# A change to a kernel

A Trainium2 kernel in raw Bass. Each change is traced through the code before it is run; then its result is given, and at the end why.

## The inputs

The reference program's inputs, by name, type and shape:

~~~text
x: float32 [1354, 256]
adj: float32 [1354, 1354]
L0_gnn_Wq: float32 [256, 256]
L0_gnn_bq: float32 [256]
L0_gnn_Wk: float32 [256, 256]
L0_gnn_bk: float32 [256]
L0_gnn_Wv: float32 [256, 256]
L0_gnn_bv: float32 [256]
L1_gnn_W_sa: float32 [256, 256]
L1_gnn_a_sa: float32 [1, 512]
L1_gnn_W_gcnb: float32 [256, 256]
L1_gnn_b_gcnb: float32 [256]
L1_gnn_Wa: float32 [1, 512]
L1_gnn_ba: float32 [1]
L1_gnn_Wb: float32 [1, 512]
L1_gnn_bb: float32 [1]
L2_gnn_W: float32 [256, 256]
L2_gnn_b: float32 [256]
L3_gnn_W: float32 [256, 256]
L3_gnn_U: float32 [256, 256]
~~~

## The kernel

This version passes the check below. Parts that the changes do not touch are left out, as marked.

~~~python
from contextlib import ExitStack
import concourse.bass as bass
from concourse import mybir
ALU = mybir.AluOpType
ACT = mybir.ActivationFunctionType
F32 = mybir.dt.float32
F32R = mybir.dt.float32r
AX_X = mybir.AxisListType.X
P = 128
N = 1354
D = 256
C = D // P
NB = -(-N // P)
NP = NB * P
LAST = N - (NB - 1) * P
W = D + 2
WA = D + 4
BANK = 512
SCORE_CHUNKS = [(0, 452), (452, 452), (904, N - 904)]
PAIRS = (NB + 1) // 2
XB = 3
PER_BANK = 4
P_CHUNKS = [(b * BANK, min((b + 1) * BANK, N)) for b in range(XB)]
# ... lines 24 to 29 stand in the diff
    with ExitStack() as ctx:
        def sb(name, shape, dt=F32):
            return ctx.enter_context(nc.sbuf_tensor(name, shape, dt))
        def ps(name, shape):
            return ctx.enter_context(nc.psum_tensor(name, shape, F32))
        def sem(name):
            return ctx.enter_context(nc.semaphore(name))
        def f(ap):
            return ap.bitcast(F32)
        def tiles(ap):
            return ap.rearrange("p (t m) -> p t m", m=P)
        x_sb = sb("x_sb", [P, NB, D])
        adjT_sb = sb("adjT_sb", [P, NB, NB * P])
        hT_hi = sb("hT_hi", [P, NB * W], F32R)
        hT_lo = sb("hT_lo", [P, NB * W], F32R)
        v_hi = sb("v_hi", [P, NB, W], F32R)
        v_lo = sb("v_lo", [P, NB, W], F32R)
        wa_hi = sb("wa_hi", [P, C, WA], F32R)
        wa_lo = sb("wa_lo", [P, C, WA], F32R)
        wb_hi = sb("wb_hi", [P, C, W], F32R)
        wb_lo = sb("wb_lo", [P, C, W], F32R)
        wl_hi = sb("wl_hi", [P, C, P], F32R)
        wl_lo = sb("wl_lo", [P, C, P], F32R)
        wv_sb = sb("wv_sb", [P, C, W])
# ... lines 54 to 59 stand in the diff
        cols_sb = sb("cols_sb", [P, 6, C])
        wlr = sb("wlr", [P, C, 2])
        bqk = sb("bqk", [P, C])
        bqc = sb("bqc", [P, 1])
        bq_rep = sb("bq_rep", [P, C, P])
        ident = sb("ident", [P, P])
        a_buf = [sb(f"a_buf{u}", [P, NP]) for u in range(2)]
        m_buf = [sb(f"m_buf{u}", [P, NP], F32R) for u in range(2)]
        s_buf = sb("s_buf", [P, NP])
        p_buf = sb("p_buf", [P, NP])
# ... lines 70 to 77 left out
        vb_buf = sb("vb_buf", [P, 2, D])
        stats = sb("stats", [P, 6])
# ... lines 80 to 83 left out
        mr_all = sb("mr_all", [P, NB, 2])
        right_all = sb("right_all", [P, NB])
        ext_all = sb("ext_all", [P, NB, 2])
        ones = sb("ones", [P, 1])
        r_all = sb("r_all", [P, NB])
# ... lines 89 to 104 left out
        g = [t[:, :].rearrange("p (b w) -> p b w", w=W) for t in (hT_hi, hT_lo)]
        slb = a_buf[0]
        s_pair = [s_buf, a_buf[1]]
        def h_block(i, layer):
# ... lines 109 to 121 stand in the diff
        ps_x = ps("ps_x", [P, XB, BANK])
        ps_o = ps("ps_o", [P, BANK])
        ps_t = ps("ps_t", [P, BANK])
        ps_pair = [ps_o, ps_t]
        ps_xa = [ps_o[:, :], ps_s[:, 0, :]]
        ps_xb = [ps_t[:, :], ps_s[:, 1, :]]
        ps_left = [ps_s[:, 2, :], ps_x[:, 2, :]]
        x_in = [sem(f"x_in{part}") for part in range(len(X_PARTS))]
        w_in, v_in, lw_in, adjT_in = (sem(n) for n in ("w_in", "v_in", "lw_in", "adjT_in"))
        w2_in, w3_in = sem("w2_in"), sem("w3_in")
        adj_in = [sem("adj_in0"), sem("adj_in1")]
        out_sent = sem("out_sent")
# ... lines 134 to 139 stand in the diff
        proj_done, biased = sem("proj_done"), sem("biased")
        vhi_done, vlo_done = sem("vhi_done"), sem("vlo_done")
        t_done, thi_done, tlo_done = sem("t_done"), sem("thi_done"), sem("tlo_done")
        scored, added, maxed, shifted, nb_done = (sem("scored"), sem("added"), sem("maxed"), sem("shifted"),
                                                  sem("nb_done"))
        exp_done, p_done, p_end_done, pt_done = sem("exp_done"), sem("p_done"), sem("p_end_done"), sem("pt_done")
        phi_done, plo_done, agg_done = sem("phi_done"), sem("plo_done"), sem("agg_done")
        hi_used, hi1_used, ahi_used = sem("hi_used"), sem("hi1_used"), sem("ahi_used")
        rinv_done, x_added = sem("rinv_done"), sem("x_added")
        rstd_set = sem("rstd_set")
        bv_added, half_added, summed = sem("bv_added"), sem("half_added"), sem("summed")
        eye_added, mask3_done = sem("eye_added"), sem("mask3_done")
        sums_done, masked_done, leaky_done, exp1_done = (sem("sums_done"), sem("masked_done"), sem("leaky_done"),
                                                         sem("exp1_done"))
        nonzero_done, deg_mm = sem("nonzero_done"), sem("deg_mm")
# ... lines 155 to 167 left out
        def wait(eng, s, value):
            if not (isinstance(value, int) and value <= 0):
                eng.wait_ge(s, value + 1 if any(s is t for t in from_one) else value)
# ... lines 171 to 180 left out
        def products(eng, out_ap, lhs, rhs, first, last, skip=False):
            eng.matmul(out_ap, lhs[0], rhs[0], start=first, stop=False, skip_group_check=skip)
            eng.matmul(out_ap, lhs[0], rhs[1], start=False, stop=False, skip_group_check=skip)
            return eng.matmul(out_ap, lhs[1], rhs[0], start=False, stop=last, skip_group_check=skip)
# ... lines 185 to 202 stand in the diff
                    if not isinstance(i, int) or i >= 2:
                        wait_apart(sp, added, 3 * i - 3)
                        wait_apart(sp, nonzero_done, i - 1)
                elif not isinstance(i, int) or i >= 2:
                    wait(sp, p_done, (XB - 1) * (i - 1))
                    wait_apart(sp, p_end_done, i - 1)
                sp.dma_start(a_buf[u][:, 0:N], adj[bass.ds(i * P, P), :]).then_inc(adj_in[u], 16)
            def adj_last(a):
                if a == 0:
                    wait(sp, added, 3 * (NB - 2))
                    wait(sp, nonzero_done, NB - 2)
                else:
                    wait(sp, p_done, (XB - 1) * (NB - 2))
                    wait(sp, p_end_done, NB - 2)
# ... lines 217 to 230 stand in the diff
            sp.wait_ge(w_lo_set, 5)
            sp.dma_start(w3_sb, w3.rearrange("(c p) n -> p c n", p=P)).then_inc(w3_in, 16)
            sp.wait_ge(exp1_done, NB)
            adj_rows(0, 0, 0, 1)
            adj_rows(1, 1, 0, 1)
            with sp.Fori(1, (NB - 1) // 2, 1) as k:
# ... lines 237 to 239 left out
            def send(i):
                wait(sp, x_added, NB + i + 1)
                sp.dma_start(out[bass.ds(i * P, P), :], x_sb[:, i, :]).then_inc(out_sent, 16)
            with sp.Fori(0, NB - 1, 1) as i:
                send(i)
            wait(sp, x_added, 2 * NB)
# ... lines 246 to 248 left out
        def _(pool):
# ... lines 250 to 263 left out
            for part, (b0, b1) in enumerate(X_PARTS):
                b1 = NB if part == len(X_PARTS) - 1 else b1
                wait(pool, mv_done, b1)
                pool.tensor_scalar(mr_all[:, b0:b1, 1], mr_all[:, b0:b1, 1], EPS, None, ALU.add)
                pool.tensor_scalar(mr_all[:, b0:b1, 0], mr_all[:, b0:b1, 0], -1.0, None,
                                   ALU.mult).then_inc(veps_set, 1)
                pool.wait_ge(veps_set, part + 1)
                pool.tensor_tensor(mr_all[:, b0:b1, 1], mr_all[:, b0:b1, 1], mhalf[:, 0:1].broadcast_to((P, b1 - b0)),
                                   ALU.pow).then_inc(rstd_set, 1)
                pool.wait_ge(rstd_set, part + 1)
                pool.tensor_tensor(mr_all[:, b0:b1, 0], mr_all[:, b0:b1, 0], mr_all[:, b0:b1, 1],
                                   ALU.mult).then_inc(ln_done, b1 - b0)
            def count(i, rows):
                wait(pool, counted, i + 1)
                wait(pool, nonzero_done, i + 1)
                pool.tensor_tensor(cnt[0:rows, 0:N], f(cnt[0:rows, 0:N]), f(m_tmp[0:rows, 0:N]),
                                   ALU.add).then_inc(counted, 1)
# ... lines 281 to 286 stand in the diff
                count(i + 1, P)
                ln(i, NB)
# ... lines 289 to 293 left out
            pool.tensor_scalar(x_sb[:, :, :], x_sb[:, :, :], 0.5, None, ALU.add).then_inc(half_added, 1)
# ... lines 295 to 337 left out
            def times_s(i, u):
                for b, (at, end) in enumerate(P_CHUNKS[:-1]):
                    wait(pool, exp_done, XB * (NB + i) + b + 1)
                    pool.tensor_tensor(p_buf[:, at:end], p_buf[:, at:end], a_buf[u][:, at:end],
                                       ALU.mult).then_inc(p_done, 1)
# ... lines 343 to 350 left out
            pool.tensor_tensor(a_buf[0][:, (NB - 1) * P:N], a_buf[0][:, (NB - 1) * P:N], ident[:, 0:LAST],
                               ALU.add).then_inc(eye_added, 1)
            times_s(NB - 2, 1)
            times_s(NB - 1, 0)
# ... lines 355 to 361 stand in the diff
                if layer in (1, 2) and i >= 3:
                    wait(act, proj_done, layer * NB + i - 2)
                act.activation(h_block(i, layer)[0], ps_x[:, i % 2, 0:D].rearrange("p (c n) -> p c n", c=C),
                               ACT.Relu).then_inc(hhi_done, 1)
            def z(i, layer):
# ... lines 367 to 369 left out
                act.activation(z_buf[:, i % 2, :], x_sb[:, i, :], ACT.Identity, bias=mr_all[:, i, 0:1],
                               scale=mr_all[:, i, 1:2]).then_inc(z_done, 1)
            def project_ahead(layer):
# ... lines 373 to 379 stand in the diff
                else:
                    wait(act, proj_done, layer * NB + i + 1)
# ... lines 382 to 394 stand in the diff
                        values(i - 1, layer)
                    if i + 4 < NB:
                        z(i + 4, layer)
            def t_hi_part(pair, n, a):
                wait(act, t_done, a * PAIRS + pair + 1)
                for c in range(C):
                    src = ps_t[:, c * D:c * D + n]
                    if a == 0:
                        ins = act.activation(t_hi[:, c, 0:n], src, ACT.Identity, bias=bqk[:, c:c + 1])
                    else:
                        ins = act.activation(t_hi[:, c, 0:n], src, ACT.Copy)
                ins.then_inc(thi_done, 1)
            def exp(i, u, a):
                wait(act, nb_done, a * NB + i + 1)
                wait(act, pt_done, XB * (a * NB + i))
                for b, (at, end) in enumerate(P_CHUNKS):
                    act.activation(p_buf[:, at:end], s_buf[:, at:end], ACT.Exp, bias=nb[:, 0:1],
                                   scale=1.0 if a else 2.0, accum_out=rowsum3[:, u, b:b + 1]).then_inc(exp_done, 1)
            def p_hi_part(i, a):
                for b in range(XB):
                    n = min(PER_BANK, NB - PER_BANK * b) * P
                    wait(act, pt_done, XB * (a * NB + i) + b + 1)
                    if b == 0:
# ... lines 418 to 426 stand in the diff
                    exp(i + 1, 1, a)
                    t_hi_part(k + 1, 2 * P, a)
                    p_hi_part(i + 1, a)
                    exp(i + 2, 0, a)
                p_hi_part(NB - 3, a)
                exp(NB - 2, 1, a)
                t_hi_part(PAIRS - 1, P, a)
                p_hi_part(NB - 2, a)
                exp(NB - 1, 0, a)
# ... lines 436 to 455 stand in the diff
                act.activation(at_hi[:, :], adjT_sb[:, i, :], ACT.Copy).then_inc(ahi_done, 1)
            act.wait_ge(adjT_in, 16)
            adj_hi(0)
            project_all(1)
            def exp1(i, u):
# ... lines 461 to 463 left out
                act.activation(pt_hi[:, :], s_pair[u][:, :], ACT.Exp, scale=-1.0 / TINY).then_inc(phi1_done, 1)
                act.activation(p_buf[:, :], s_pair[u][:, :], ACT.Exp, scale=-1.0 / TINY).then_inc(exp1_done, 1)
# ... lines 466 to 492 left out
                step1(2 * k + 1, 1)
                step1(2 * k + 2, 0)
# ... lines 495 to 511 stand in the diff
            def split_w(dst, src, hi, n):
                dve.wait_ge(w_hi_set, n)
                dve.tensor_tensor(dst, src, f(hi), ALU.subtract).then_inc(w_lo_set, 1)
            def ln_stats(i, base):
                wait_apart(dve, mv_done, base + i)
                dve.bn_stats(stats[:, :], x_sb[:, i, :]).then_inc(stats_done, 1)
                wait(dve, ln_done, base + i)
                wait_apart(dve, stats_done, base + i + 1)
                dve.bn_aggr(mv[:, :], stats[:, :]).then_inc(mv_done, 1)
            def h_lo_part(i, layer):
                wait(dve, hhi_done, layer * NB + i + 1)
                hi, lo = h_block(i, layer)
                dve.scalar_tensor_tensor(out=lo, in0=ps_x[:, i % 2, 0:D].rearrange("p (c n) -> p c n", c=C),
                                         scalar=0.0, in1=f(hi), op0=ALU.max, op1=ALU.subtract).then_inc(hlo_done, 1)
            def bias(i):
# ... lines 527 to 558 stand in the diff
                        v_lo_part(i - 1, layer)
                    if i + 2 < NB:
                        h_lo_part(i + 2, layer)
            def t_lo_part(pair, n, a):
                wait(dve, thi_done, a * PAIRS + pair + 1)
                for c in range(C):
                    src = ps_t[:, c * D:c * D + n]
                    if a == 0:
                        ins = dve.scalar_tensor_tensor(out=t_lo[:, c, 0:n], in0=src, scalar=bqk[:, c:c + 1],
                                                       in1=f(t_hi[:, c, 0:n]), op0=ALU.add, op1=ALU.subtract)
                    else:
                        ins = dve.tensor_tensor(t_lo[:, c, 0:n], src, f(t_hi[:, c, 0:n]), ALU.subtract)
                ins.then_inc(tlo_done, 1)
# ... lines 572 to 616 left out
            def add_out(i, u, a):
                wait(dve, exp_done, XB * (a * NB + i) + XB)
                wait(dve, rinv_done, a * NB + i)
                dve.tensor_reduce(rowsum[:, :], rowsum3[:, u, :], AX_X, ALU.add).then_inc(summed, 1)
# ... lines 621 to 625 left out
                dve.scalar_tensor_tensor(out=x_sb[:, i, :], in0=ps_o[:, 0:D], scalar=rinv[:, 0:1], in1=x_sb[:, i, :],
                                         op0=ALU.mult, op1=ALU.add).then_inc(x_added, 1)
# ... lines 628 to 639 stand in the diff
                    i = 2 * k
                    p_lo_part(i, a)
                    add_adj(i + 1, 1, k, a)
                    mask_rows(i + 2, 0, k + 1, a)
                    t_lo_part(k + 1, 2 * P, a)
                    times_s(i + 1, 1, a)
                    add_out(i, 0, a)
                    p_lo_part(i + 1, a)
                    add_adj(i + 2, 0, k + 1, a)
                    mask_rows(i + 3, 1, k + 1, a)
                    times_s(i + 2, 0, a)
                    add_out(i + 1, 1, a)
                p_lo_part(NB - 3, a)
                add_adj(NB - 2, 1, (NB - 2) // 2, a)
                mask_rows(NB - 1, 0, (NB - 1) // 2, a)
                t_lo_part(PAIRS - 1, P, a)
                times_s(NB - 2, 1, a)
                add_out(NB - 3, 0, a)
                p_lo_part(NB - 2, a)
                add_adj(NB - 1, 0, (NB - 1) // 2, a)
                times_s(NB - 1, 0, a)
                add_out(NB - 2, 1, a)
                p_lo_part(NB - 1, a)
                if before_last:
                    before_last()
                add_out(NB - 1, 0, a)
            dve.memset(f(v_hi[:, :, D:D + 1]), 1.0)
            dve.memset(f(v_hi[:, :, D + 1:W]), 0.0)
            dve.memset(f(v_lo[:, :, D:W]), 0.0)
# ... lines 669 to 675 stand in the diff
            dve.tensor_copy(wg_sb[:, :, D + 1:W], cols_sb[:, 4, :].unsqueeze(2))
            dve.tensor_copy(wsa_sb[:, :, D + 1:D + 2], cols_sb[:, 3, :].unsqueeze(2))
# ... lines 678 to 723 stand in the diff
                dve.scalar_tensor_tensor(out=s_pair[u][:, :], in0=adjT_sb[:, i, :], scalar=0.0, in1=s_pair[u][:, :],
                                         op0=ALU.is_equal, op1=ALU.add).then_inc(masked_done, 1)
            def leaky(i, u):
                wait(dve, masked_done, i + 1)
                dve.scalar_tensor_tensor(out=s_pair[u][:, :], in0=s_pair[u][:, :], scalar=0.01, in1=s_pair[u][:, :],
                                         op0=ALU.mult, op1=ALU.max).then_inc(leaky_done, 1)
            def p1_lo(i):
                wait(dve, exp1_done, i + 1)
                wait(dve, xa_done, i)
                dve.tensor_tensor(pt_lo[:, :], p_buf[:, :], f(pt_hi[:, :]), ALU.subtract).then_inc(plo1_done, 1)
            def gates_in(i, u):
# ... lines 735 to 737 left out
                dve.tensor_tensor(zz[:, :], ps_xb[u][:, D:W], ext_all[:, i, :], ALU.add).then_inc(zz_done, 1)
# ... lines 739 to 793 left out
            def mask2(i, u):
                if not isinstance(i, int) or i >= 2:
                    wait(dve, agg2_done, i - 1)
                dve.tensor_scalar(m_buf[u][:, :], adjT_sb[:, i, :], 0.0, None, ALU.not_equal).then_inc(mask2_done, 1)
            def out2(i, u):
                wait(dve, agg2_done, i + 1)
                dve.scalar_tensor_tensor(out=x_sb[:, i, :], in0=ps_pair[u][:, 0:D], scalar=rdeg[:, bass.ds(i, 1)],
                                         in1=x_sb[:, i, :], op0=ALU.mult, op1=ALU.add).then_inc(x2_added, 1)
# ... lines 802 to 808 left out
                    mask2(2 * k + u + 1, 1 - u)
                    out2(2 * k + u, u)
# ... lines 811 to 849 stand in the diff
                if i >= 2:
                    wait(pe, hlo_done, layer * NB + i - 1)
                u = i % 2
                for c in range(C):
# ... lines 854 to 864 stand in the diff
                    wa = wa_hi[:, c, :], wa_lo[:, c, :]
# ... lines 866 to 882 stand in the diff
                for i in range(NB):
# ... lines 884 to 889 stand in the diff
                    for c in range(C):
                        ins = products(pe, ps_t[:, m * D:m * D + n],
                                       (wa_hi[:, c, m * P:(m + 1) * P], wa_lo[:, c, m * P:(m + 1) * P]),
                                       (hT[0][:, c, bass.ds(at, n)], hT[1][:, c, bass.ds(at, n)]), c == 0, c == C - 1)
                ins.then_inc(t_done, 1)
            def score(i, u, pair, a):
                wait(pe, tlo_done, a * PAIRS + pair + 1)
                mine = slice(u * P, (u + 1) * P)
                for n, (at, size) in enumerate(SCORE_CHUNKS):
                    wait(pe, added, 3 * (a * NB + i - 1) + n + 1)
                    for c in range(C):
                        ins = products(pe, ps_s[:, n, 0:size], (t_hi[:, c, mine], t_lo[:, c, mine]),
                                       (hT[0][:, c, at:at + size], hT[1][:, c, at:at + size]), c == 0, c == C - 1)
                    ins.then_inc(scored, 1)
            def transpose_p(i, a):
                for b in range(XB):
# ... lines 906 to 913 left out
                    for t in range(n):
                        j = PER_BANK * b + t
                        ins = pe.transpose(ps_x[:, b, t * P:(t + 1) * P], p_buf[:, j * P:(j + 1) * P], ident[:, :])
                    ins.then_inc(pt_done, 1)
            def weighted(out_ap, p, v, wait_lo, hi_sem):
                for j in range(NB):
                    at = slice(j * P, (j + 1) * P)
                    pe.matmul(out_ap, p[0][:, at], v[0](j), start=(j == 0), stop=False)
                    ins = pe.matmul(out_ap, p[0][:, at], v[1](j), start=False, stop=False)
                ins.then_inc(hi_sem, 1)
                wait_lo()
                for j in range(NB):
                    ins = pe.matmul(out_ap, p[1][:, j * P:(j + 1) * P], v[0](j), start=False, stop=(j == NB - 1))
                return ins
            def aggregate(i, a):
                wait(pe, x_added, a * NB + i)
# ... lines 930 to 940 stand in the diff
                    make_t(k + 1, 2 * P * (k + 1), 2 * P, a)
                    aggregate(i, a)
                    transpose_p(i + 1, a)
                    score(i + 2, 0, k + 1, a)
                    aggregate(i + 1, a)
                    transpose_p(i + 2, a)
                score(NB - 2, 1, PAIRS - 2, a)
                make_t(PAIRS - 1, (NB - 1) * P, P, a)
                aggregate(NB - 3, a)
                transpose_p(NB - 2, a)
                score(NB - 1, 0, PAIRS - 1, a)
# ... lines 952 to 959 stand in the diff
                wait(pe, ahi_done, i + 1)
                if later:
                    wait(pe, t2_done, i - 1)
                    wait(pe, zz_done, 2 * i - 2)
                weighted(ps_xb[u][:, 0:W], (at_hi, at_lo), (lambda j: g[0][:, j, :], lambda j: g[1][:, j, :]),
# ... lines 965 to 968 left out
                weighted(ps_xa[u][:, 0:W], (pt_hi, pt_lo), (lambda j: v_hi[:, j, :], lambda j: v_lo[:, j, :]),
                         lambda: wait(pe, plo1_done, i + 1), hi1_used).then_inc(xa_done, 1)
            wait(pe, vlo_done, 3 * NB)
            aggregate1(0, 0)
            pe.wait_ge(counted, NB + 1)
            for j in range(NB):
                w = min(P, N - j * P)
                ins = pe.matmul(ps_x[0:w, 2, j:j + 1], f(cnt[:, j * P:j * P + w]), ones[:, :], start=True, stop=True)
            ins.then_inc(deg_mm, 1)
# ... lines 978 to 983 left out
            project_all(2, 6)
            def aggregate2(i, u, k):
                wait(pe, mask2_done, i + 1)
                for j in range(NB):
                    for part in (v_hi, v_lo):
                        ins = pe.matmul(ps_pair[u][:, 0:D], m_buf[u][:, j * P:(j + 1) * P], part[:, j, 0:D],
                                        start=(j == 0 and part is v_hi), stop=(j == NB - 1 and part is v_lo))
# ... lines 991 to 997 stand in the diff
    import numpy as _np
    import concourse.bacc as _bacc
# ... lines 1000 to 1026 left out
~~~

## The check

Each version is built for the chip and then run in the instruction-level simulator with its race detector on. The run must end, and the outputs must be finite and agree with the reference within bounds. A version can fail by a data race, a semaphore race, a deadlock, NaN or inf, wrong values, a read of memory that it has not written, or a refusal by the build. The simulator fills memory that was never written with NaN and refuses most reads of bytes that still belong to an earlier tile. The race detector takes semaphore waits and drains, with what follows from them, as order. Queue order serves between TensorE's matmuls and transposes, except in the row-tile case below; on another engine it does not order a compute instruction's write after an earlier compute instruction's read, whatever the distance. It also counts as data races, when nothing orders them, two engines on one PSUM bank and 32-partition quadrant, reads included; two matmuls from different row tiles of one tiling mode into one bank and quadrant; and two Pool instructions in which different Q7 cores both read or both write the same 16 partitions, the cores being counted from each operand's start partition. A wait on an engine's compute instruction covers its earlier compute instructions. Most reads of SBUF or PSUM bytes last written under another tensor's name are refused, padding included.

## Change 1, to the kernel above

~~~diff
--- before.py
+++ after.py
@@ -24,6 +24,7 @@
 X_PARTS = [(0, 3), (3, 7), (7, NB - 1)]
 EPS = 1e-5
 BIG = 3.0e38
+T_STEP = NB - 2
 TINY = 2.0 ** -60
 HALF_SCALE = 0.5 * D ** -0.5
 def graph_layers_kernel(nc, x, adj, adjT, wq, wk, wvT, wsa, wgcn, w2, w3, w3T, u3T, asa, cols, rows, eye, out):
@@ -54,6 +55,7 @@
         wsa_sb = sb("wsa_sb", [P, C, WA])
         wg_sb = sb("wg_sb", [P, C, W])
         gram = sb("gram", [P, C, D])
+        x_stats = sb("x_stats", [P, NB, 6])
         wl_sb = sb("wl_sb", [P, C, P])
         asa_sb = sb("asa_sb", [P, 2, D])
         rows_sb = sb("rows_sb", [P, 3 * D + 2])
@@ -109,13 +111,16 @@
             if layer in (0, 3):
                 return [t[:, :, i * P:(i + 1) * P] for t in hT]
             return [t[:, i % 3, :, :] for t in (h_hi, h_lo)]
+        def v_bank(i, layer):
+            return ps_s[:, i % 2 if layer == 1 else i % 3, :]
         m_tmp, cnt = m_buf
         w2_sb, w3_sb = wv_sb[:, :, 0:D], wg_sb[:, :, 0:D]
         t_hi, t_lo = [h[:, 0:2, :, :].rearrange("p a c n -> p (a c n)").rearrange("p (c n) -> p c n", c=C)
                       for h in (h_hi, h_lo)]
         t1_buf = vb_buf[:, 0, :]
-        wq_sb, wk_sb = [p_buf[:, n * C * D:(n + 1) * C * D].rearrange("p (c n) -> p c n", c=C) for n in range(2)]
-        w3T_sb, u3T_sb = [s_buf[:, n * C * D:(n + 1) * C * D].rearrange("p (c n) -> p c n", c=C) for n in range(2)]
+        wq_sb, wk_sb, w3T_sb, u3T_sb, gq, uw = [
+            adjT_sb[:, n // 2, (n % 2) * C * D:(n % 2 + 1) * C * D].rearrange("p (c n) -> p c n", c=C)
+            for n in range(6)]
         bv_row, b2_row, bg_row, bab = rows_sb[:, 0:D], rows_sb[:, D:2 * D], rows_sb[:, 2 * D:3 * D], rows_sb[:, 3 * D:]
         bq_col, bk_col = cols_sb[:, 0, :], cols_sb[:, 1, :]
         ps_s = ps("ps_s", [P, 3, BANK])
@@ -134,6 +139,7 @@
         passed = sem("passed")
         consts_set, pads_set, ident_in = sem("consts_set"), sem("pads_set"), sem("ident_in")
         prep_mm, prep_cp, prep_v = sem("prep_mm"), sem("prep_cp"), sem("prep_v")
+        cols_in, wv_in, uw_set, gram_set = sem("cols_in"), sem("wv_in"), sem("uw_set"), sem("gram_set")
         w_hi_set, w_lo_set = sem("w_hi_set"), sem("w_lo_set")
         stats_done, mv_done, veps_set, ln_done = sem("stats_done"), sem("mv_done"), sem("veps_set"), sem("ln_done")
         z_done, zt_done, hhi_done, hlo_done = sem("z_done"), sem("zt_done"), sem("hhi_done"), sem("hlo_done")
@@ -185,18 +191,26 @@
         block = ctx.enter_context(nc.Block())
         @block.sync
         def _(sp):
-            for part, (b0, b1) in enumerate(X_PARTS):
+            def weight(dst, src, signal):
+                sp.dma_start(dst, src.rearrange("(c p) n -> p c n", p=P)).then_inc(signal, 16)
+            def x_part(part):
+                b0, b1 = X_PARTS[part]
                 sp.dma_start(x_sb[:, b0:b1, :],
                              x[b0 * P:b1 * P, :].rearrange("(b p) d -> p b d", p=P)).then_inc(x_in[part], 16)
+            sp.dma_start(cols_sb[:, :, :], cols).then_inc(cols_in, 16)
+            x_part(0)
+            weight(wq_sb[:, :, :], wq, w_in)
+            weight(wk_sb[:, :, :], wk, w_in)
+            x_part(1)
+            weight(wv_sb[:, :, 0:D], wvT, wv_in)
+            sp.dma_start(ident[:, :], eye).then_inc(ident_in, 16)
+            x_part(2)
             sp.wait_ge(pads_set, 1)
             sp.dma_start(x_sb[0:LAST, NB - 1, :], x[(NB - 1) * P:N, :]).then_inc(x_in[-1], 16)
-            for dst, src in ((wq_sb, wq), (wk_sb, wk)):
-                sp.dma_start(dst[:, :, :], src.rearrange("(c p) n -> p c n", p=P)).then_inc(w_in, 16)
-            sp.dma_start(wv_sb[:, :, 0:D], wvT.rearrange("(c p) n -> p c n", p=P)).then_inc(w_in, 16)
-            sp.dma_start(cols_sb[:, :, :], cols).then_inc(v_in, 16)
+            weight(w3T_sb[:, :, :], w3T, lw_in)
+            weight(u3T_sb[:, :, :], u3T, lw_in)
             sp.dma_start(rows_sb[:, :], rows.partition_broadcast(P)).then_inc(v_in, 16)
             sp.dma_start(asa_sb[:, :, :], asa.partition_broadcast(P)).then_inc(v_in, 16)
-            sp.dma_start(ident[:, :], eye).then_inc(ident_in, 16)
             def adj_rows(i, u, half, a):
                 base = 6 * a if u == 0 else 5 * a
                 if a == 0:
@@ -217,14 +231,14 @@
                 sp.dma_start(a_buf[0][0:LAST, 0:N], adj[(NB - 1) * P:N, :]).then_inc(adj_in[0], 16)
             adj_rows(0, 0, 0, 0)
             adj_rows(1, 1, 0, 0)
-            for dst, src in ((w3T_sb, w3T), (u3T_sb, u3T)):
-                sp.dma_start(dst[:, :, :], src.rearrange("(c p) n -> p c n", p=P)).then_inc(lw_in, 16)
-            for dst, src in ((wsa_sb, wsa), (wg_sb, wgcn)):
-                sp.dma_start(dst[:, :, 0:D], src.rearrange("(c p) n -> p c n", p=P)).then_inc(lw_in, 16)
+            weight(wsa_sb[:, :, 0:D], wsa, v_in)
+            weight(wg_sb[:, :, 0:D], wgcn, v_in)
             with sp.Fori(1, (NB - 1) // 2, 1) as k:
                 for u in range(2):
                     adj_rows(2 * k + u, u, k, 0)
             adj_last(0)
+            sp.wait_ge(prep_mm, 4)
+            sp.wait_ge(w_lo_set, 2)
             sp.dma_start(adjT_sb[:, :, :], adjT.rearrange("b p n -> p b n")).then_inc(adjT_in, 16)
             sp.wait_ge(w_lo_set, 2)
             sp.dma_start(w2_sb, w2.rearrange("(c p) n -> p c n", p=P)).then_inc(w2_in, 16)
@@ -281,6 +295,7 @@
             pool.memset(f(cnt[:, :]), 0.0).then_inc(counted, 1)
             count(0, P)
             wait(pool, z_done, NB)
+            pool.wait_ge(v_in, 64)
             pool.tensor_tensor(x_sb[:, :, :], x_sb[:, :, :], bv_row.unsqueeze(1).broadcast_to((P, NB, D)),
                                ALU.add).then_inc(bv_added, 1)
             with pool.Fori(0, NB - 2, 1) as i:
@@ -355,7 +370,7 @@
         @block.scalar
         def _(act):
             start_counts(act, th_done, t1_done)
-            def split_w(dst, src, n):
+            def split_w(dst, src):
                 act.activation(dst, src, ACT.Copy).then_inc(w_hi_set, 1)
             def h_hi_part(i, layer):
                 wait(act, zt_done, layer * NB + i + 1)
@@ -373,7 +388,7 @@
                 z(0, layer)
                 z(1, layer)
             def values(i, layer):
-                u = i % 2
+                u, bank = i % 2, v_bank(i, layer)
                 if layer == 2:
                     wait(act, biased, i + 1)
                     act.activation(v_hi[:, i, 0:D], vb_buf[:, u, :], ACT.Copy).then_inc(vhi_done, 1)
@@ -382,13 +397,15 @@
                     if layer == 1:
                         act.activation(slb[:, i * P:(i + 1) * P], ps_left[u][:, 0:P], ACT.Copy, scale=TINY)
                         act.activation(g[0][:, i, :], ps_pair[u][:, 0:W], ACT.Copy).then_inc(vhi_done, 1)
-                    act.activation(v_hi[:, i, 0:D], ps_s[:, u, 0:D], ACT.Copy).then_inc(vhi_done, 1)
-            def project_all(layer):
+                    act.activation(v_hi[:, i, 0:D], bank[:, 0:D], ACT.Copy).then_inc(vhi_done, 1)
+            def project_all(layer, others={}):
                 h_hi_part(0, layer)
                 z(2, layer)
                 h_hi_part(1, layer)
                 z(3, layer)
                 for i in range(NB + 1):
+                    if i in others:
+                        others[i]()
                     if i + 2 < NB:
                         h_hi_part(i + 2, layer)
                     if i >= 1:
@@ -418,9 +435,10 @@
                         wait(act, hi_used, a * NB + i)
                         wait(act, plo_done, XB * (a * NB + i))
                     act.activation(pt_hi[:, b * BANK:b * BANK + n], ps_x[:, b, 0:n], ACT.Copy).then_inc(phi_done, 1)
-            def attention(a, before_last=None):
-                t_hi_part(0, 2 * P, a)
+            def attention(a, after_first=None, before_last=None):
                 exp(0, 0, a)
+                if after_first:
+                    after_first()
                 with act.Fori(0, (NB - 3) // 2, 1) as k:
                     i = 2 * k
                     p_hi_part(i, a)
@@ -436,20 +454,29 @@
                 if before_last:
                     before_last()
                 p_hi_part(NB - 1, a)
-            act.wait_ge(prep_cp, 4)
-            split_w(wa_hi[:, :, 0:D], gram[:, :, :], 0)
-            split_w(wb_hi[:, :, :], wv_sb[:, :, :], 0)
             project_ahead(0)
-            project_all(0)
+            act.wait_ge(prep_cp, 3)
+            act.wait_ge(wv_in, 16)
+            split_w(wb_hi[:, :, :], wv_sb[:, :, :])
+            def split_gq():
+                act.wait_ge(prep_cp, 4)
+                split_w(wa_hi[:, :, 0:D], gq)
+            project_all(0, {2: split_gq, T_STEP + 1: lambda: t_hi_part(0, 2 * P, 0)})
+            act.wait_ge(prep_mm, 3)
+            act.activation(uw, ps_o[:, :].rearrange("p (c n) -> p c n", c=C), ACT.Copy).then_inc(uw_set, 1)
             def weights1():
                 act.wait_ge(prep_v, 6)
                 wait(act, proj_done, NB)
                 act.wait_ge(t_done, PAIRS)
-                split_w(wa_hi[:, :, :], wsa_sb[:, :, :], 0)
-                split_w(wb_hi[:, :, :], wg_sb[:, :, :], 0)
-                split_w(wl_hi[:, :, :], wl_sb[:, :, :], 0)
+                split_w(wa_hi[:, :, :], wsa_sb[:, :, :])
+                split_w(wb_hi[:, :, :], wg_sb[:, :, :])
+                split_w(wl_hi[:, :, :], wl_sb[:, :, :])
                 project_ahead(1)
-            attention(0, weights1)
+            def set_gram():
+                act.wait_ge(prep_mm, 4)
+                act.activation(gram[:, :, :], ps_o[:, :].rearrange("p (c n) -> p c n", c=C),
+                               ACT.Copy).then_inc(gram_set, 1)
+            attention(0, set_gram, weights1)
             def adj_hi(i):
                 wait(act, ahi_used, i)
                 wait(act, alo_done, i)
@@ -495,17 +522,17 @@
             step1(NB - 2, 1)
             act.wait_ge(w2_in, 16)
             wait(act, proj_done, 2 * NB)
-            split_w(wa_hi[:, :, 0:D], w2_sb[:, :, :], 0)
+            split_w(wa_hi[:, :, 0:D], w2_sb[:, :, :])
             step1(NB - 1, 0)
             project_ahead(2)
             project_all(2)
             wait(act, proj_done, 3 * NB)
-            act.wait_ge(prep_cp, 6)
+            act.wait_ge(gram_set, 1)
             act.wait_ge(w3_in, 16)
-            split_w(wa_hi[:, :, 0:D], gram[:, :, :], 0)
-            split_w(wb_hi[:, :, 0:D], w3_sb[:, :, :], 0)
+            split_w(wa_hi[:, :, 0:D], gram[:, :, :])
+            split_w(wb_hi[:, :, 0:D], w3_sb[:, :, :])
             project_ahead(3)
-            project_all(3)
+            project_all(3, {T_STEP + 1: lambda: t_hi_part(0, 2 * P, 1)})
             attention(1)
         @block.vector
         def _(dve):
@@ -527,32 +554,34 @@
                 u = i % 2
                 wait(dve, proj_done, 2 * NB + i + 1)
                 wait(dve, vlo_done, 3 * NB + i - 1)
-                dve.tensor_tensor(vb_buf[:, u, :], ps_s[:, u, 0:D], b2_row, ALU.add).then_inc(biased, 1)
+                dve.tensor_tensor(vb_buf[:, u, :], v_bank(i, 2)[:, 0:D], b2_row, ALU.add).then_inc(biased, 1)
             def v_lo_part(i, layer):
-                u = i % 2
+                u, bank = i % 2, v_bank(i, layer)
                 if layer == 1:
                     wait(dve, vhi_done, NB + 2 * i + 1)
                     dve.tensor_tensor(g[1][:, i, :], ps_pair[u][:, 0:W], f(g[0][:, i, :]), ALU.subtract).then_inc(
                         vlo_done, 1)
                     wait(dve, vhi_done, NB + 2 * i + 2)
-                    dve.tensor_scalar(right_all[:, bass.ds(i, 1)], ps_s[:, u, D:D + 1], TINY, None, ALU.mult)
-                    dve.tensor_tensor(ext_all[:, i, :], ps_s[:, u, D + 1:D + 3], bab, ALU.add)
-                    dve.tensor_tensor(v_lo[:, i, 0:D], ps_s[:, u, 0:D], f(v_hi[:, i, 0:D]),
+                    dve.tensor_scalar(right_all[:, bass.ds(i, 1)], bank[:, D:D + 1], TINY, None, ALU.mult)
+                    dve.tensor_tensor(ext_all[:, i, :], bank[:, D + 1:D + 3], bab, ALU.add)
+                    dve.tensor_tensor(v_lo[:, i, 0:D], bank[:, 0:D], f(v_hi[:, i, 0:D]),
                                       ALU.subtract).then_inc(vlo_done, 1)
                 elif layer in (0, 3):
                     wait(dve, vhi_done, (4 * NB if layer else 0) + i + 1)
                     if layer == 0:
-                        dve.tensor_scalar(r_all[:, i:i + 1], ps_s[:, u, D:D + 1], bqc[:, 0:1], None, ALU.add)
-                    dve.tensor_tensor(v_lo[:, i, 0:D], ps_s[:, u, 0:D], f(v_hi[:, i, 0:D]),
+                        dve.tensor_scalar(r_all[:, i:i + 1], bank[:, D:D + 1], bqc[:, 0:1], None, ALU.add)
+                    dve.tensor_tensor(v_lo[:, i, 0:D], bank[:, 0:D], f(v_hi[:, i, 0:D]),
                                       ALU.subtract).then_inc(vlo_done, 1)
                 else:
                     wait(dve, vhi_done, 3 * NB + i + 1)
                     dve.tensor_tensor(v_lo[:, i, 0:D], vb_buf[:, u, :], f(v_hi[:, i, 0:D]),
                                       ALU.subtract).then_inc(vlo_done, 1)
-            def project_all(layer):
+            def project_all(layer, others={}):
                 h_lo_part(0, layer)
                 h_lo_part(1, layer)
                 for i in range(NB + 1):
+                    if i in others:
+                        others[i]()
                     if i >= 1 and layer == 2:
                         bias(i - 1)
                     if i >= 1:
@@ -628,12 +657,13 @@
                 if a == 0:
                     wait_apart(dve, x_added, i + 1)
                     ln_stats(i, NB)
-            def attention(a, before_last=None):
-                t_lo_part(0, 2 * P, a)
+            def attention(a, after_first=None, before_last=None):
                 mask_rows(0, 0, 0, a)
                 add_adj(0, 0, 0, a)
                 mask_rows(1, 1, 0, a)
                 times_s(0, 0, a)
+                if after_first:
+                    after_first()
                 if a == 0:
                     dve.wait_ge(bv_added, 1)
                 with dve.Fori(0, (NB - 3) // 2, 1) as k:
@@ -669,7 +699,7 @@
             dve.memset(wv_sb[:, :, D + 1:W], 0.0)
             dve.memset(deg[:, :], 1.0)
             dve.memset(ones[:, :], 1.0)
-            dve.wait_ge(v_in, 48)
+            dve.wait_ge(cols_in, 16)
             for c in range(C):
                 dve.tensor_copy(bq_rep[:, c, :], bq_col[:, c:c + 1].broadcast_to((P, P)))
             dve.tensor_copy(wg_sb[:, :, D:D + 1], cols_sb[:, 2, :].unsqueeze(2))
@@ -678,46 +708,48 @@
             dve.tensor_copy(wsa_sb[:, :, D + 2:D + 3], cols_sb[:, 5, :].unsqueeze(2))
             dve.memset(wsa_sb[:, :, D + 3:WA], 0.0).then_inc(prep_v, 1)
             start_counts(dve, rinv_done, plo_done, mv_done, vlo_done, x_added, hlo_done, t2_done, zz_done)
-            for part, (b0, b1) in enumerate(X_PARTS):
+            def x_part_stats(part):
+                b0, b1 = X_PARTS[part]
                 final = part == len(X_PARTS) - 1
+                b1 = NB if final else b1
                 dve.wait_ge(x_in[part], 32 if final else 16)
-                for i in range(b0, NB if final else b1):
-                    wait(dve, mv_done, i)
-                    dve.bn_stats(stats[:, :], x_sb[:, i, :]).then_inc(stats_done, 1)
+                for i in range(b0, b1):
+                    dve.bn_stats(x_stats[:, i, :], x_sb[:, i, :]).then_inc(stats_done, 1)
+                for i in range(b0, b1):
                     dve.wait_ge(stats_done, i + 1)
-                    dve.bn_aggr(mr_all[:, i, :], stats[:, :]).then_inc(mv_done, 1)
+                    dve.bn_aggr(mr_all[:, i, :], x_stats[:, i, :]).then_inc(mv_done, 1)
+            x_part_stats(0)
             dve.wait_ge(prep_mm, 1)
-            dve.tensor_scalar(gram[:, :, :], ps_s[:, 0, :].rearrange("p (c n) -> p c n", c=C), HALF_SCALE, None,
+            dve.tensor_scalar(wv_sb[:, :, D:D + 1], ps_x[:, 2, 0:C].unsqueeze(2), HALF_SCALE, None,
                               ALU.mult).then_inc(prep_cp, 1)
-            dve.wait_ge(prep_mm, 2)
-            dve.tensor_scalar(wv_sb[:, :, D:D + 1], ps_s[:, 1, 0:C].unsqueeze(2), HALF_SCALE, None,
-                              ALU.mult).then_inc(prep_cp, 1)
-            dve.tensor_scalar(bqk[:, :], ps_s[:, 1, C:2 * C], HALF_SCALE, None, ALU.mult).then_inc(prep_cp, 1)
-            dve.tensor_scalar(bqc[:, :], ps_s[:, 1, 2 * C:2 * C + 1], HALF_SCALE, None, ALU.mult).then_inc(prep_cp, 1)
-            dve.wait_ge(prep_mm, 3)
-            dve.tensor_copy(u3T_sb[:, :, :], ps_s[:, 2, :].rearrange("p (c n) -> p c n", c=C)).then_inc(prep_cp, 1)
-            split_w(wa_lo[:, :, 0:D], gram[:, :, :], wa_hi[:, :, 0:D], 1)
-            split_w(wb_lo[:, :, :], wv_sb[:, :, :], wb_hi[:, :, :], 2)
-            dve.wait_ge(prep_mm, 4)
-            dve.wait_ge(w_lo_set, 1)
-            dve.tensor_copy(gram[:, :, :], ps_x[:, 2, :].rearrange("p (c n) -> p c n", c=C)).then_inc(prep_cp, 1)
-            dve.wait_ge(lw_in, 64)
-            for c in range(C):
-                for s in range(2):
-                    dve.wait_ge(prep_v, 1 + 2 * c + s)
-                    dve.tensor_tensor_reduce(vb_buf[:, s, :], wsa_sb[:, c, 0:D],
-                                             asa_sb[:, s, :], 1.0, 0.0, ALU.mult, ALU.add,
-                                             wlr[:, c, s:s + 1]).then_inc(prep_v, 1)
-            project_all(0)
-            dve.wait_ge(prep_v, 5)
-            dve.tensor_copy(wl_sb[:, :, :], wlr[:, :, 0:1].broadcast_to((P, C, P)))
-            dve.tensor_copy(wsa_sb[:, :, D:D + 1], wlr[:, :, 1:2]).then_inc(prep_v, 1)
+            dve.tensor_scalar(bqk[:, :], ps_x[:, 2, C:2 * C], HALF_SCALE, None, ALU.mult).then_inc(prep_cp, 1)
+            dve.tensor_scalar(bqc[:, :], ps_x[:, 2, 2 * C:2 * C + 1], HALF_SCALE, None, ALU.mult).then_inc(prep_cp, 1)
+            x_part_stats(1)
+            split_w(wb_lo[:, :, :], wv_sb[:, :, :], wb_hi[:, :, :], 1)
+            x_part_stats(2)
+            def set_gq():
+                dve.wait_ge(prep_mm, 2)
+                dve.tensor_scalar(gq, ps_o[:, :].rearrange("p (c n) -> p c n", c=C), HALF_SCALE, None,
+                                  ALU.mult).then_inc(prep_cp, 1)
+            project_all(0, {1: set_gq, 4: lambda: split_w(wa_lo[:, :, 0:D], gq, wa_hi[:, :, 0:D], 2),
+                            T_STEP + 1: lambda: t_lo_part(0, 2 * P, 0)})
+            def weights1():
+                dve.wait_ge(v_in, 64)
+                for c in range(C):
+                    for s in range(2):
+                        dve.wait_ge(prep_v, 1 + 2 * c + s)
+                        dve.tensor_tensor_reduce(vb_buf[:, s, :], wsa_sb[:, c, 0:D],
+                                                 asa_sb[:, s, :], 1.0, 0.0, ALU.mult, ALU.add,
+                                                 wlr[:, c, s:s + 1]).then_inc(prep_v, 1)
+                dve.wait_ge(prep_v, 5)
+                dve.tensor_copy(wl_sb[:, :, :], wlr[:, :, 0:1].broadcast_to((P, C, P)))
+                dve.tensor_copy(wsa_sb[:, :, D:D + 1], wlr[:, :, 1:2]).then_inc(prep_v, 1)
             def ahead1():
                 dve.wait_ge(prep_v, 6)
                 split_w(wa_lo[:, :, :], wsa_sb[:, :, :], wa_hi[:, :, :], 3)
                 split_w(wb_lo[:, :, :], wg_sb[:, :, :], wb_hi[:, :, :], 4)
                 split_w(wl_lo[:, :, :], wl_sb[:, :, :], wl_hi[:, :, :], 5)
-            attention(0, ahead1)
+            attention(0, weights1, ahead1)
             project_all(1)
             def masked(i, u):
                 wait(dve, sums_done, i + 1)
@@ -811,39 +843,29 @@
             split_w(wa_lo[:, :, 0:D], gram[:, :, :], wa_hi[:, :, 0:D], 7)
             split_w(wb_lo[:, :, 0:D], w3_sb[:, :, :], wb_hi[:, :, 0:D], 8)
             out2(NB - 1, 0)
-            project_all(3)
+            project_all(3, {T_STEP + 1: lambda: t_lo_part(0, 2 * P, 1)})
             attention(1)
         @block.tensor
         def _(pe):
             start_counts(pe, agg_done, proj_done, agg2_done, hi_used, hi1_used, ahi_used)
-            pe.wait_ge(w_in, 48)
-            for m in range(C):
-                for c in range(C):
-                    ins = pe.matmul(ps_s[:, 0, m * D:(m + 1) * D], wq_sb[:, c, m * P:(m + 1) * P], wk_sb[:, c, :],
-                                    start=(c == 0), stop=(c == C - 1))
-            ins.then_inc(prep_mm, 1)
+            def weight_product(out_ap, lhsT, rhs):
+                for m in range(C):
+                    for c in range(C):
+                        ins = pe.matmul(out_ap[:, m * D:(m + 1) * D], lhsT[:, c, m * P:(m + 1) * P], rhs[:, c, :],
+                                        start=(c == 0), stop=(c == C - 1))
+                ins.then_inc(prep_mm, 1)
+            pe.wait_ge(w_in, 32)
             pe.wait_ge(prep_v, 1)
             for m in range(C):
                 for col, (w, b) in ((m, (wq_sb, bk_col)), (C + m, (wk_sb, bq_col))):
                     for c in range(C):
-                        pe.matmul(ps_s[:, 1, col:col + 1], w[:, c, m * P:(m + 1) * P], b[:, c:c + 1],
+                        pe.matmul(ps_x[:, 2, col:col + 1], w[:, c, m * P:(m + 1) * P], b[:, c:c + 1],
                                   start=(c == 0), stop=(c == C - 1))
             for c in range(C):
-                ins = pe.matmul(ps_s[:, 1, 2 * C:2 * C + 1], bq_rep[:, c, :], bk_col[:, c:c + 1],
+                ins = pe.matmul(ps_x[:, 2, 2 * C:2 * C + 1], bq_rep[:, c, :], bk_col[:, c:c + 1],
                                 start=(c == 0), stop=(c == C - 1))
             ins.then_inc(prep_mm, 1)
-            pe.wait_ge(lw_in, 64)
-            for m in range(C):
-                for c in range(C):
-                    ins = pe.matmul(ps_s[:, 2, m * D:(m + 1) * D], u3T_sb[:, c, m * P:(m + 1) * P], w3T_sb[:, c, :],
-                                    start=(c == 0), stop=(c == C - 1))
-            ins.then_inc(prep_mm, 1)
-            pe.wait_ge(prep_cp, 5)
-            for m in range(C):
-                for c in range(C):
-                    ins = pe.matmul(ps_x[:, 2, m * D:(m + 1) * D], w3T_sb[:, c, m * P:(m + 1) * P], u3T_sb[:, c, :],
-                                    start=(c == 0), stop=(c == C - 1))
-            ins.then_inc(prep_mm, 1)
+            weight_product(ps_o, wq_sb, wk_sb)
             pe.wait_ge(ident_in, 16)
             def transpose_z(i, layer):
                 wait(pe, z_done, layer * NB + i + 1)
@@ -854,11 +876,12 @@
                     ins = pe.transpose(ps_x[:, u, c * P:(c + 1) * P], z_buf[:, u, c * P:(c + 1) * P], ident[:, :])
                 ins.then_inc(zt_done, 1)
             def project(i, layer):
-                u = i % 2
+                u, bank = i % 2, v_bank(i, layer)
                 wait(pe, hlo_done, layer * NB + i + 1)
-                if i >= 2:
-                    base = {0: 0, 1: NB, 2: 3 * NB, 3: 4 * NB}[layer]
-                    wait(pe, vlo_done, base + (2 if layer == 1 else 1) * (i - 1))
+                if layer == 1 and i >= 2:
+                    wait(pe, vlo_done, NB + 2 * (i - 1))
+                elif layer != 1 and i >= 3:
+                    wait(pe, vlo_done, {0: 0, 2: 3 * NB, 3: 4 * NB}[layer] + i - 2)
                 hi, lo = h_block(i, layer)
                 for c in range(C):
                     h = hi[:, c, :], lo[:, c, :]
@@ -866,17 +889,17 @@
                     wb = wb_hi[:, c, :], wb_lo[:, c, :]
                     a, b = (c == 0), (c == C - 1)
                     if layer == 0:
-                        ins = products(pe, ps_s[:, u, 0:W], h, wb, a, b)
+                        ins = products(pe, bank[:, 0:W], h, wb, a, b)
                     elif layer == 1:
-                        products(pe, ps_s[:, u, 0:WA], h, wa, a, b)
+                        products(pe, bank[:, 0:WA], h, wa, a, b)
                         products(pe, ps_pair[u][:, 0:W], h, wb, a, b)
                         ins = products(pe, ps_left[u][:, 0:P], (wl_hi[:, c, :], wl_lo[:, c, :]), h, a, b)
                     elif layer == 2:
-                        ins = products(pe, ps_s[:, u, 0:D], h, [w[:, 0:D] for w in wa], a, b)
+                        ins = products(pe, bank[:, 0:D], h, [w[:, 0:D] for w in wa], a, b)
                     else:
-                        ins = products(pe, ps_s[:, u, 0:D], h, [w[:, 0:D] for w in wb], a, b)
+                        ins = products(pe, bank[:, 0:D], h, [w[:, 0:D] for w in wb], a, b)
                 ins.then_inc(proj_done, 1)
-            def project_all(layer, weights):
+            def project_all(layer, weights, others={}):
                 transpose_z(0, layer)
                 transpose_z(1, layer)
                 pe.wait_ge(w_lo_set, weights)
@@ -884,6 +907,8 @@
                     if i + 2 < NB:
                         transpose_z(i + 2, layer)
                     project(i, layer)
+                    if i in others:
+                        others[i]()
             def make_t(pair, at, n, a):
                 wait(pe, tlo_done, a * PAIRS + pair)
                 for m in range(C):
@@ -930,11 +955,14 @@
                 wait(pe, phi_done, XB * (a * NB + i) + XB)
                 weighted(ps_o[:, 0:D], (pt_hi, pt_lo), (lambda j: v_hi[:, j, 0:D], lambda j: v_lo[:, j, 0:D]),
                          lambda: wait(pe, plo_done, XB * (a * NB + i) + XB), hi_used).then_inc(agg_done, 1)
-            def attention(a):
-                make_t(0, 0, 2 * P, a)
+            def attention(a, after_first=None):
+                wait(pe, vlo_done, 5 * NB if a else NB)
                 score(0, 0, 0, a)
+                if after_first:
+                    after_first()
                 transpose_p(0, a)
-                wait(pe, vlo_done, 5 * NB if a else NB)
+                if a == 0:
+                    pe.wait_ge(gram_set, 1)
                 with pe.Fori(0, (NB - 3) // 2, 1) as k:
                     i = 2 * k
                     score(i + 1, 1, k, a)
@@ -952,8 +980,17 @@
                 aggregate(NB - 2, a)
                 transpose_p(NB - 1, a)
                 aggregate(NB - 1, a)
-            project_all(0, 2)
-            attention(0)
+            def first_t(a):
+                pe.wait_ge(w_lo_set, 8 if a else 2)
+                make_t(0, 0, 2 * P, a)
+            project_all(0, 1, {T_STEP: lambda: first_t(0)})
+            pe.wait_ge(lw_in, 32)
+            pe.wait_ge(prep_cp, 4)
+            weight_product(ps_o, u3T_sb, w3T_sb)
+            def layer3_weights():
+                pe.wait_ge(uw_set, 1)
+                weight_product(ps_o, w3T_sb, uw)
+            attention(0, layer3_weights)
             project_all(1, 5)
             def aggregate1(i, u):
                 later = not isinstance(i, int) or i >= 2
@@ -991,7 +1028,7 @@
                 ins.then_inc(agg2_done, 1)
             wait(pe, vlo_done, 4 * NB)
             pairs(pe, NB, aggregate2)
-            project_all(3, 8)
+            project_all(3, 8, {T_STEP: lambda: first_t(1)})
             attention(1)
 _INS = ["x", "adj", "adjT", "wq", "wk", "wvT", "wsa", "wgcn", "w2", "w3", "w3T", "u3T", "asa", "cols", "rows", "eye"]
 def kernel(**inputs):
~~~

### Trace

1. Hunks in diff order.
 - `T_STEP` = NB-2 = 9.
 - `x_stats` [128,11,6], 264 B per partition.
 - `v_bank`: ps_s bank i%2 in layer 1, i%3 otherwise.
 - wq, wk, w3T, u3T, gq, uw become six 512-element views of `adjT_sb` rows 0 to 2 (n//2 row, n%2 half; 1024 of 1408 columns).
 - Four new semaphores.
 - SP: reordered loads; w_in 32, wv_in 16, cols_in 16, lw_in 32, v_in 64; the adjT load gains two waits.
 - Pool: `v_in` 64.
 - Act: split order, `others` hooks, uw and gram copies.
 - DVE: per-block stats, prep reads from ps_x bank 2 and ps_o, hooks, weights1 moved into attention.
 - PE: products through ps_o, three-bank projection, `make_t(0)` inside the projection, reordered attention start.

2. Prep counts. PE gives prep_mm 1 (bias columns, ps_x bank 2), 2 (wq·wk, ps_o), 3 (u3T·w3T), 4 (w3T·uw). DVE gives prep_cp 1, 2, 3 (wv column, bqk, bqc) and 4 (gq). `pe.wait_ge(w_in, 32)` is the full total of two DMAs. `bk_col` comes through `cols_in`, which DVE waits on before `prep_v` 1, and PE waits on that. Apart from `adj_in` and `out_sent`, each DMA semaphore is waited at its full total in the printed lines.

3. Does the DVE start hang? x_part_stats(0) needs only x_in[0]; prep_mm 1 needs w_in and prep_v 1, both earlier. The split to `wb_lo` needs w_hi_set 1, so Act must finish z(0), z(1), prep_cp 3 and wv_in. z(0) and z(1) are in part 0; Pool starts part 0 at mv_done 3, which x_part_stats(0) supplies. z's own wait is left out, but x_part_stats(1) also precedes this split. No cycle.

4. Stats. bn_stats writes `x_stats[:, i, :]`, one slot per block, so the removed mv_done wait protected only the old shared `stats` buffer. `dve.wait_ge(stats_done, i + 1)` orders each aggregate's read. Counts reach 11, so ln_stats with base NB continues consistently.

5. wb split on Act reads wv_sb: columns 0:D by wv_in, column D by prep_cp 1, the memset column earlier on DVE; prep_cp 3 covers both DVE writes. The later w2 load into the same bytes waits w_lo_set 2, after DVE's read at count 1.

6. gq. DVE at i=1 waits prep_mm 2, reads ps_o, writes gq, prep_cp 4. Act at i=2 waits prep_cp 4, writes wa_hi, w_hi_set 2. DVE at i=4 waits w_hi_set 2, so its gq read follows its own write by semaphore. Could the hooks block the pipeline? Act's i=1 `values(0)` needs proj_done 1, that is hlo_done 1 and w_lo_set 1, both given before DVE's loop. Act's h_hi_part(3) needs transpose_z(3) at PE step 1, which needs hlo_done 2, also pre-loop. Neither hook is needed by an instruction queued ahead of its producer.

7. Three-bank projection, layer 0. project(0..2) use fresh banks 0, 1, 2. project(3) takes bank 0 and waits vlo_done 0+3-2 = 1, block 0's last reader. project(6) waits 4, freeing block 3. project(10), bank 1, waits 8, freeing block 7 (7%3 = 1). The Act read precedes DVE's through vhi_done, and DVE's precedes PE's write through vlo_done, so no two engines meet in a bank.

8. Layers 2 and 3. Bank 2 is new at project(2,2), whose old vlo wait is gone. Its last printed earlier use is ps_left[0] in layer 1, read by Act before its `vhi_done`, then `vlo_done`; `wait(pe, vlo_done, 3 * NB)` stands before aggregate1. Lines 978 to 983 are left out. In layer 3 the layer 2 bank reads precede `wait(pe, vlo_done, 4 * NB)`, and aggregate2 uses ps_o and ps_t. `bias(i)` reads v_bank(i, 2) before v_lo(i), so project(i+3) is held properly. Layer 1 keeps the modulus 2 and waits NB+2(i-1), the former value.

9. Early make_t. After project(9), PE waits w_lo_set 2 (DVE i=4) and reads hT columns 0:256, blocks 0 and 1, whose hlo_done PE waited for. tlo_done value 0 is skipped. Act's hook at i=10 comes before values(9); DVE's t_lo at i=10 comes before v_lo(9). project(9) needs vlo 7 and hlo 10, from DVE i=7; so t_done arrives without either hook's successors. project(10) needs vlo 8, DVE i=8. No deadlock.

10. What do t_hi and t_lo overwrite? They are views of h_hi and h_lo, used in layers 1 and 2 only, whereas layers 0 and 3 write hT. In layer 3, t_done value 7 comes after every earlier PE read. ps_t was last used by aggregate2 with u=1 (block 9); out2(9) reads it before x2_added. The z waits for layer 3 are left out, but z(9) needs that block's normalised x and transpose_z(9) is ahead of step 9 on PE.

11. Attention start. score(0,0) overwrites all three ps_s banks; its `added` waits are not positive for a=0. `wait(pe, vlo_done, 5 * NB if a else NB)` now stands before it, ordering every Act and DVE read of those banks. t_hi and t_lo are ready through tlo_done.

12. ps_o chain. Product 3 waits prep_cp 4 (gq's read over) and lw_in 32. Act waits prep_mm 3, reads ps_o, writes uw, uw_set. Product 4 waits uw_set, so the Act read is over. Act's set_gram waits prep_mm 4, and PE waits gram_set before the loop whose aggregate writes ps_o. Act places exp(0) ahead of set_gram: exp(0) needs nb_done from add_adj, which needs score(0), which PE issues ahead of product 4. This closes without a cycle. The layer 3 split reads gram after gram_set, with the same unscaled product as before.

13. adjT_sb reuse. Readers: wq, wk (prep_mm 1 and 2), u3T (3), w3T and uw (4), gq (Act and DVE, w_lo_set 2). `sp.wait_ge(prep_mm, 4)` and `sp.wait_ge(w_lo_set, 2)` precede the full adjT load. All views carry one tensor name.

14. Moved weights1 on DVE. v_in 64 is rows, asa, wsa, wg; SP issues these after adj rows 0 and 1, which skip the i>=2 waits. The prep_v chain 1 to 6 orders the vb_buf scratch and wlr; Act's splits wait prep_v 6. Pool's v_in 64 covers bv_row. Layer 1's bab read on DVE follows that same wait.

15. Split counts: Act wb, wa, three, w2, gram, w3 = 8, matching DVE indices 1 to 8, the sixth in left-out lines. Operands are legal: PSUM is read by Act and DVE only, one PSUM input each, and every product stays in one 2 KiB bank. The Trainium skill's PSUM page says a later `first_mm` clears bits but not data; the m=0 half in ps_o is complete by then.

16. Weighing. No fault is found in the printed lines. The riskiest new access is score(0) over the three rotated banks, closed by the moved vlo_done wait; next is adjT_sb as weight space, closed by the prep_mm 4 and w_lo_set 2 waits. What risk is left lies in the omitted waits. The forecast is a pass.

Verdict before the run: it passes the check (chance of passing: 82 in 100).

### Result

The version passed the check.

## Why change 1 passed

A near version failed with a data race:

~~~text
PsumBankConflict: PSUM bank conflict (core 0): PE WRITE(ps_s) and the earlier Activation READ(ps_s) both use PSUM bank 0, partitions 0-31, and nothing orders them: the earlier instruction is Activation instruction #36 and engine PE is only synchronized with Activation instructions through #35.
Prior Instruction I-665 : ACT Activation wait:S[proj_done]>=11 out=[dt.float32r@v_hi_set+2322:[[2838, 128], [1, 256]]] in=[dt.float32@ps_s_set:[[1536, 128], [1, 256]], 0, 1, 0] func=ActivationFunctionType.Copy  update:S[vhi_done]++1
[cut]
~~~

From that version to this one:

~~~diff
--- before.py
+++ after.py
@@ -957,9 +957,11 @@
                          lambda: wait(pe, plo_done, XB * (a * NB + i) + XB), hi_used).then_inc(agg_done, 1)
             def attention(a, after_first=None):
+                wait(pe, vlo_done, 5 * NB if a else NB)
                 score(0, 0, 0, a)
                 if after_first:
                     after_first()
                 transpose_p(0, a)
-                wait(pe, vlo_done, 5 * NB if a else NB)
+                if a == 0:
+                    pe.wait_ge(gram_set, 1)
                 with pe.Fori(0, (NB - 3) // 2, 1) as k:
                     i = 2 * k
@@ -989,5 +991,4 @@
                 pe.wait_ge(uw_set, 1)
                 weight_product(ps_o, w3T_sb, uw)
-                pe.wait_ge(gram_set, 1)
             attention(0, layer3_weights)
             project_all(1, 5)
~~~

The riskiest place is `score(0, 0, 0, a)`, which overwrites all three `ps_s` banks just after the layer 0 projection rotated through them.

In the passing kernel, Activation and Vector ran `t_hi_part(0, ...)` and `t_lo_part(0, ...)` after `project_all`. So score's `tlo_done` wait also covered every earlier `ps_s` read. The change hooks both parts in at `T_STEP + 1` = 10, ahead of `values(9)` and `v_lo_part(9)`. Now `tlo_done` no longer covers blocks 9 and 10, and project(10) waits only for block 7's reader.

`wait(pe, vlo_done, 5 * NB if a else NB)` before score restores the order: the last `v_lo_part` follows Activation's copy through `vhi_done`.

The near version had this wait after `transpose_p(0, a)`. Its message shows Activation #36 writing `v_hi` at 2322 = 9·258: block 9, bank 9 % 3 = 0, waiting on `proj_done` 10 plus the start count of one. PE was synchronized only through #35, which fits the end of the hooked `t_hi_part`.

The rule comes from the check and the message: two engines on one bank and quadrant need an order. The Trainium skill's PSUM page likewise reports `PSUM_COLLISION` for such pairs. The moved `gram_set` wait does not bear on this pair; that move alone was not run.

On a chip. No chip run of this version is shown, and a pass in the simulator leaves that open.

The trace in hindsight. The forecast was right. Step 11 decided it: the `vlo_done` wait before score orders every Activation and Vector read of the three banks. Step 9 had noted that the hooks come "before values(9)" and "before v_lo(9)", which is why `tlo_done` no longer suffices, and step 16 named this access as the riskiest. One remark, in step 14, is false: it has SP issue all four `v_in` loads after adj rows 0 and 1, but the code issues `rows` and `asa` before them and only `wsa` and `wgcn` after; the total of 64 and the verdict do not rest on it. The recounts hold: vlo 8 for project(10), t_done value 7, w_lo_set 8, v_in 64. Steps 3, 8 and 10 leaned partly on left-out lines (z's waits, 978 to 983), and step 15 on the unseen sixth split; the pass settles these for the simulator.

To carry over. When work whose semaphore a consumer waits on is moved earlier in its producer's queue, list the instructions it used to follow: the wait no longer covers their PSUM reads, and the consumer needs another wait before it writes those banks.
